# A change to a kernel

A Trainium2 kernel in Tile. Each change is traced through the code before it is run; then its result is given, and at the end why.

## The inputs

From the reference program:

~~~python
kernel_name = 'mk_recurrent_d4_jaxref_r8_c793d5'
~~~

The reference program's inputs, by name, type and shape:

~~~text
L0_attn_x: float32 [8, 512, 128]
L0_attn_Wq: float32 [128, 128]
L0_attn_bq: float32 [128]
L0_attn_Wk: float32 [128, 128]
L0_attn_bk: float32 [128]
L0_attn_Wv: float32 [128, 128]
L0_attn_bv: float32 [128]
L0_attn_Wo: float32 [128, 128]
L0_attn_bo: float32 [128]
L0_ffn_qweights: int32 [6, 128, 128]
L0_ffn_scales: float32 [6, 128, 8]
L0_ffn_biases: float32 [6, 128]
L0_ffn_lora_a: float32 [6, 32, 128]
L0_ffn_lora_b: float32 [6, 128, 32]
L0_ffn_ln_gamma: float32 [3, 128]
L0_ffn_ln_beta: float32 [3, 128]
L1_attn_Wk: float32 [128, 128]
L1_attn_Wv: float32 [128, 128]
L1_attn_Wr: float32 [128, 128]
L1_attn_Wo: float32 [128, 128]
L1_attn_time_decay: float32 [128]
L1_attn_time_first: float32 [128]
L1_attn_time_mix_key: float32 [128]
L1_attn_time_mix_value: float32 [128]
L1_attn_time_mix_receptance: float32 [128]
L1_ffn_router_w: float32 [8, 128]
L1_ffn_expert_bias: float32 [8]
L1_ffn_w1: float32 [8, 256, 128]
L1_ffn_w3: float32 [8, 256, 128]
L1_ffn_w2: float32 [8, 128, 256]
L1_ffn_sw1: float32 [2, 256, 128]
L1_ffn_sw3: float32 [2, 256, 128]
L1_ffn_sw2: float32 [2, 128, 256]
L2_attn_wq: float32 [128, 128]
L2_attn_wk: float32 [128, 128]
L2_attn_wv: float32 [128, 128]
L2_attn_wgq: float32 [128, 64]
L2_attn_wgk: float32 [128, 64]
L2_attn_wgv: float32 [128, 64]
L2_attn_r_out_w: float32 [64, 128]
L2_attn_gate_local_w: float32 [16, 8]
L2_attn_gate_remote_w: float32 [16, 8]
L2_attn_w_out: float32 [128, 128]
L2_ffn_theta: float32 [128, 128]
L2_ffn_phi: float32 [128, 128]
L2_ffn_theta_noise: float32 [128, 128]
L2_ffn_phi_noise: float32 [128, 128]
L3_attn_Wq: float32 [128, 2048]
L3_attn_Wk: float32 [128, 2048]
L3_attn_Wv: float32 [128, 2048]
L3_attn_Wo: float32 [2048, 128]
L3_attn_omega: float32 [16, 32]
L3_attn_mu_raw: float32 [16]
L3_attn_sigma_raw: float32 [16]
L3_attn_eta_raw: float32 [16]
L3_attn_gamma_raw: float32 [16]
L3_attn_tau: float32 [16]
L3_attn_nu_raw: float32 [16]
L3_ffn_ln_gamma: float32 [128]
L3_ffn_ln_beta: float32 [128]
L3_ffn_mu: float32 [128, 16, 16]
L3_ffn_scale: float32 [1]
L3_ffn_w1: float32 [16, 128, 32]
L3_ffn_b1: float32 [16, 32]
L3_ffn_w2: float32 [16, 32, 128]
L3_ffn_b2: float32 [16, 128]
~~~

## The kernel

This version passes the check below. Parts that the changes do not touch are left out, as marked.

~~~python
import math
from contextlib import ExitStack
import concourse.bass as bass
import concourse.tile as tile
from concourse import mybir
from concourse.bass import ts
from concourse.masks import make_identity
F32 = mybir.dt.float32
I32 = mybir.dt.int32
AF = mybir.ActivationFunctionType
ALU = mybir.AluOpType
AX = mybir.AxisListType
PSUM = bass.MemoryType.PSUM
P = 128
B = 8
S = 512
NT = B * S
TB = 512
NTB = NT // TB
NTILE = NT // P
NEG = -1.0e30
EPS = 1e-5
class Net:
    def __init__(self, ctx, tc, ins):
        self.tc = tc
        self.nc = nc = tc.nc
        self.ins = ins
        cp = ctx.enter_context(tc.tile_pool(name="consts", bufs=1))
        self.cp = cp
        self.ident = cp.tile([P, P], F32, tag="ident", name="ident")
        make_identity(nc, self.ident)
        self.ones = cp.tile([P, P], F32, tag="ones", name="ones")
        nc.gpsimd.memset(self.ones, 1.0)
        self.inv_d = cp.tile([P, 1], F32, tag="inv_d", name="inv_d")
        nc.gpsimd.memset(self.inv_d, 1.0 / P)
        self.neg_half = cp.tile([P, 1], F32, tag="neg_half", name="neg_half")
        nc.gpsimd.memset(self.neg_half, -0.5)
        self.cmat = cp.tile([P, P], F32, tag="cmat", name="cmat")
        nc.vector.tensor_scalar(self.cmat, self.ident, -1.0 / P, None, ALU.add)
        self.hm = cp.tile([P, 16], F32, tag="hm", name="hm")
        nc.gpsimd.memset(self.hm, 1.0)
        nc.gpsimd.affine_select(
            out=self.hm, in_=self.hm, compare_op=ALU.is_ge, fill=0.0,
            base=0, pattern=[[-8, 16]], channel_multiplier=1,
        )
# ... lines 46 to 51 stand in the diff
        t = pool.tile(list(src.shape), src.dtype, tag=name, name=name)
        (engine or self.nc.sync).dma_start(t, src)
        return t
    def in_order(self, engine):
        tc = self.tc
        class Ordered:
            def __getattr__(self, name):
                op = getattr(engine, name)
                def call(*args, **kwargs):
                    ins = op(*args, **kwargs)
                    tc.keep_in_program_order(ins)
                    return ins
                return call
        return Ordered()
    def token_sums(self, stat, t, sq, col):
        for k in range(TB // P):
            self.nc.tensor.matmul(
                stat[:, 4 * t + k : 4 * t + k + 1], lhsT=sq[:, ts(k, P)], rhs=col,
                start=True, stop=True,
            )
    def over_rows(self, ps, r, t):
        for k in range(TB // P):
            self.nc.tensor.matmul(
                ps[:, ts(k, P)],
                lhsT=r[:, 4 * t + k : 4 * t + k + 1].to_broadcast([P, P]),
                rhs=self.ident, start=True, stop=True,
            )
    def inv_std(self, pool, stat):
        n = stat.shape[1]
        var = pool.tile([P, n], F32, tag="var", name="var")
        self.nc.vector.tensor_scalar(var, stat, EPS, None, ALU.add)
        r = pool.tile([P, n], F32, tag="rstd", name="rstd")
        self.nc.gpsimd.tensor_tensor(r, var, self.neg_half.to_broadcast([P, n]), ALU.pow)
        return r
    def layer_norm(self, x, xn, gamma=None, beta=None):
        nc, tc = self.nc, self.tc
        with tc.tile_pool(name="ln_s", bufs=3) as sp, tc.tile_pool(
            name="ln_p", bufs=5, space=PSUM
        ) as pp, tc.tile_pool(name="ln_st", bufs=1, space=PSUM) as stp:
            stat = stp.tile([P, NTILE], F32, tag="stat", name="stat")
            def sums(g):
                st = stat[:, 8 * g : 8 * g + 8]
                for t in range(2):
                    cols = ts(2 * g + t, TB)
                    ps = pp.tile([P, TB], F32, tag="ps", name="ps")
                    nc.tensor.matmul(ps, lhsT=self.cmat, rhs=x[:, cols], start=True, stop=True)
                    nc.vector.tensor_copy(xn[:, cols], ps)
                    sq = sp.tile([P, TB], F32, tag="sq", name="sq")
                    nc.scalar.activation(sq, ps, AF.Square)
                    self.token_sums(st, t, sq, self.inv_d)
                return self.inv_std(sp, st)
            def scaled(g, r):
                for t in range(2):
                    cols = ts(2 * g + t, TB)
                    ps = pp.tile([P, TB], F32, tag="ps", name="ps")
                    self.over_rows(ps, r, t)
                    nc.vector.tensor_tensor(xn[:, cols], xn[:, cols], ps, ALU.mult)
                    if gamma is not None:
                        nc.vector.tensor_scalar(
                            xn[:, cols], xn[:, cols], gamma, beta, ALU.mult, ALU.add
                        )
            last = None
            for g in range(NTB // 2):
                r = sums(g)
                if last is not None:
                    scaled(*last)
                last = (g, r)
            scaled(*last)
    def gated_add(self, x, s, g, t, pool):
        nc = self.nc
        sg = pool.tile([P, TB], F32, tag="sg", name="sg")
        nc.scalar.activation(sg, g, AF.Silu)
        pr = pool.tile([P, TB], F32, tag="pr", name="pr")
        nc.vector.tensor_tensor(pr, s[:, ts(t, TB)], sg, ALU.mult)
        nc.gpsimd.tensor_tensor(x[:, ts(t, TB)], x[:, ts(t, TB)], pr, ALU.add)
    def softmax_exp(self, pool, ps, scale, mask, H, K):
        nc = self.nc
        s = pool.tile([P, H, K], F32, tag="sm_s", name="sm_s")
        nc.vector.scalar_tensor_tensor(
            s, ps, scale, mask.unsqueeze(1).to_broadcast([P, H, K]), ALU.mult, ALU.add
        )
        mx = pool.tile([P, H], F32, tag="sm_m", name="sm_m")
        nc.vector.tensor_reduce(mx, s, AX.X, ALU.max)
        nc.gpsimd.tensor_tensor(
            s, s, mx.unsqueeze(2).to_broadcast([P, H, K]), ALU.subtract
        )
        e = pool.tile([P, H, K], F32, tag="sm_e", name="sm_e")
        nc.scalar.activation(e, s, AF.Exp)
        return e
    def window_mask(self, m, W, first):
        nc = self.nc
        nc.gpsimd.memset(m, 0.0)
        for i in range(P // W):
            q = m[i * W : (i + 1) * W, :]
            if first and i == 0:
                nc.gpsimd.affine_select(
                    out=q, in_=q, compare_op=ALU.is_ge, fill=NEG,
                    base=0, pattern=[[-1, 2 * W]], channel_multiplier=1,
                )
                continue
            nc.gpsimd.affine_select(
                out=q, in_=q, compare_op=ALU.is_ge, fill=NEG,
                base=W, pattern=[[-1, 2 * W]], channel_multiplier=1,
            )
            nc.gpsimd.affine_select(
                out=q, in_=q, compare_op=ALU.is_ge, fill=NEG,
                base=-1, pattern=[[1, 2 * W]], channel_multiplier=-1,
            )
def l0_attention(net, xn, s_out):
    nc, tc = net.nc, net.tc
    W, H, HD = 64, 16, 8
    AHEAD = 3
    scale = HD**-0.5
    with ExitStack() as st:
        p1 = st.enter_context(tc.tile_pool(name="a0_1", bufs=1))
        p2 = st.enter_context(tc.tile_pool(name="a0_2", bufs=2))
        p3 = st.enter_context(tc.tile_pool(name="a0_3", bufs=3))
        p5 = st.enter_context(tc.tile_pool(name="a0_5", bufs=AHEAD + 1))
        p_sc = st.enter_context(tc.tile_pool(name="a0_sc", bufs=2, space=PSUM))
        p_t = st.enter_context(tc.tile_pool(name="a0_t", bufs=3, space=PSUM))
        p_av = st.enter_context(tc.tile_pool(name="a0_av", bufs=1, space=PSUM))
        w = net.load(p1, "a0_w")
        bias = net.load(p1, "a0_b")
        masks = []
        for first in (True, False):
# ... lines 177 to 182 stand in the diff
            nc.gpsimd.memset(vw, 1.0)
            vws.append(vw)
        sums = p_av.tile([P, 2, H, HD + 1], F32, tag="av", name="av")
        pe, dve, act, pool = (
            net.in_order(e) for e in (nc.tensor, nc.vector, nc.scalar, nc.gpsimd)
        )
        q, kb, ot = {}, {}, {}
        def project(b):
# ... lines 191 to 210 stand in the diff
            vw = vws[b % 2]
            for w0, n in ((0, 4), (4, 3)):
                ps = p_t.tile([P, 4, P], F32, tag="t", name="ps_v")
                for i in range(n):
                    c0 = b * S + (w0 + i) * W
                    pe.matmul(
# ... lines 217 to 246 stand in the diff
                ALU.mult, ALU.add,
            )
            mx = p5.tile([P, 8], F32, tag="mx", name="mx")
            dve.tensor_reduce(mx, e[u], AX.X, ALU.max)
            pool.tensor_tensor(
                e[u], e[u], mx.unsqueeze(2).to_broadcast([P, 8, 2 * W]), ALU.subtract
            )
        def turned(u):
            pts = []
            for g in range(2):
                tp = p_t.tile([P, 4, P], F32, tag="t", name="tp")
                for j in range(4):
                    pe.transpose(tp[:, j, :], e[u][:, 4 * g + j, :], net.ident)
                pt = p3.tile([P, 4, P], F32, tag="pt", name="pt")
                act.copy(pt, tp)
                pts.append(pt)
            return pts
        def weigh(u, pts):
            b, m, hh = u // U, u // 2 % 4, u % 2
            for g in range(2):
                for j in range(4):
                    h = 8 * hh + 4 * g + j
                    for i in range(2):
                        pe.matmul(
                            sums[i * W : (i + 1) * W, m % 2, h, :],
                            lhsT=pts[g][:, j, ts(i, W)],
                            rhs=vws[b % 2][:, max(2 * m + i - 1, 0), h, :],
                            start=True, stop=True,
                        )
        def norm(u):
            av = sums[:, u // 2 % 2]
            rec = p3.tile([P, H], F32, tag="rec", name="rec")
            dve.reciprocal(rec, av[:, :, HD])
            o = p3.tile([P, H, HD], F32, tag="o", name="o")
            dve.tensor_tensor(
                o, av[:, :, 0:HD], rec.unsqueeze(2).to_broadcast([P, H, HD]), ALU.mult
            )
            return o
        def out_rows(u, o):
            b, m = u // U, u // 2 % 4
            tp = p_t.tile([P, 4, P], F32, tag="t", name="tpo")
            pe.transpose(tp[:, 0, :], o.rearrange("p h d -> p (h d)"), net.ident)
            if m == 0:
                ot[b] = p2.tile([P, S], F32, tag="ot", name="ot")
            act.activation(ot[b][:, ts(m, P)], tp[:, 0, :], AF.Identity, bias=bias[:, 2:3])
        def finish(b):
            ps = p_t.tile([P, S], F32, tag="t", name="ps_o")
            pe.matmul(ps, lhsT=w[:, 3, :], rhs=ot[b], start=True, stop=True)
            dve.tensor_scalar(s_out[:, ts(b, S)], ps, bias[:, 3:4], None, ALU.add)
        N = B * U
        for _ in project(0):
            pass
        for u in range(AHEAD):
            scores(u)
        act.activation(e[0], e[0], AF.Exp)
        act.activation(e[1], e[1], AF.Exp)
        todo = iter(())
        for u in range(N + 2):
            if u < N and u % U == 0 and u // U + 1 < B:
                todo = project(u // U + 1)
            ended = u >= 1 and u <= N and u % 2 == 0
            if u < N:
                pts = turned(u)
            if ended:
                o = norm(u - 1)
# ... lines 312 to 322 left out
def l0_ffn(net, x, xn, s):
    nc, tc = net.nc, net.tc
    with ExitStack() as st:
        p1 = st.enter_context(tc.tile_pool(name="f0_1", bufs=1))
# ... lines 327 to 333 left out
        bias = net.load(p1, "f0_b")
        gb = net.load(p1, "f0_g")
        sc = p1.tile([P, 6, P], F32, tag="sc", name="sc")
        for g in range(8):
            nc.sync.dma_start(
                sc[16 * g : 16 * g + 16, :, :].rearrange("p a b -> p (a b)"),
# ... lines 340 to 344 left out
        nc.vector.tensor_tensor(wt, wt, sc, ALU.mult)
        for i in range(6):
            ps = pp.tile([P, TB], F32, tag="ps", name="ps_l")
# ... lines 348 to 351 left out
        for blk in range(3):
            w0 = wt[:, 2 * blk, :]
            mean = p3.tile([P, 1], F32, tag="mean", name="mean")
            nc.vector.tensor_reduce(mean, w0, AX.X, ALU.add)
            nc.vector.tensor_scalar(mean, mean, 1.0 / P, None, ALU.mult)
            nc.vector.tensor_scalar(w0, w0, mean, None, ALU.subtract)
        ps = pp.tile([P, TB], F32, tag="ps", name="ps_b")
        nc.tensor.matmul(ps[:, 0:6], lhsT=net.cmat, rhs=bias, start=True, stop=True)
# ... lines 360 to 363 left out
        def feed(g):
            cols = slice(2 * g * TB, 2 * g * TB + 2 * TB)
            h = hs[:, cols]
            for blk in range(3):
# ... lines 368 to 371 left out
                for t in range(2):
                    ps = pp.tile([P, TB], F32, tag="ps", name="ps_0")
# ... lines 374 to 380 left out
                    nc.scalar.activation(sq, ps, AF.Square, bias=bc[:, i0 : i0 + 1])
                    net.token_sums(stat, t, sq, net.inv_d)
                r = net.inv_std(p3, stat)
                yield
                for t in range(2):
                    ps = pp.tile([P, TB], F32, tag="ps", name="ps_r")
                    net.over_rows(ps, r, t)
                    nc.vector.tensor_tensor(c[:, ts(t, TB)], c[:, ts(t, TB)], ps, ALU.mult)
                nc.scalar.activation(
                    c, c, AF.Gelu, bias=gb[:, 3 + blk : 4 + blk], scale=gb[:, blk : blk + 1]
                )
                yield
                for t in range(2):
                    ps = pp.tile([P, TB], F32, tag="ps", name="ps_1")
# ... lines 395 to 397 left out
                    nc.vector.scalar_tensor_tensor(
                        h[:, ts(t, TB)], ps, bias[:, i1 : i1 + 1], src[:, ts(t, TB)],
                        ALU.add, ALU.add,
                    )
                yield
        live = []
        for g in range(NTB // 2):
            live.append(feed(g))
# ... lines 406 to 410 left out
def l1_layer(net, x, xn, s_out):
    nc, tc = net.nc, net.tc
    with ExitStack() as st:
        experts = L1Experts(net, st)
        p1 = st.enter_context(tc.tile_pool(name="a1_1", bufs=1))
        p2 = st.enter_context(tc.tile_pool(name="a1_2", bufs=2))
# ... lines 417 to 436 left out
            ps = pp.tile([P, S], F32, tag="ps", name="ps_mix")
# ... lines 438 to 449 left out
        for i in range(2):
            row = []
            for nm, v in (("mx", -1e38), ("num", 0.0), ("den", 0.0)):
                a = p1.tile([P, S + 1], F32, tag=f"{nm}{i}", name=f"{nm}{i}")
                nc.gpsimd.memset(a[:, 0:1], v)
                row.append(a)
            states.append(row)
        def work(tag):
            return p2.tile([P, S], F32, tag=tag, name=tag)
        def attend(b):
            mx, num, den = states[b % 2]
            k, v = work("k"), work("v")
            nc.scalar.copy(k, mixed(0, b))
            nc.scalar.copy(v, mixed(1, b))
            nc.vector.tensor_tensor_scan(
                mx[:, 1 : S + 1], td.to_broadcast([P, S]), k, -1e38, ALU.add, ALU.max
# ... lines 466 to 468 left out
            ex = p2.tile([P, 4, S], F32, tag="ex", name="ex")
# ... lines 470 to 489 left out
            ps = pp.tile([P, S], F32, tag="ps", name="ps_o")
            nc.tensor.matmul(ps, lhsT=w[:, 3, :], rhs=up, start=True, stop=True)
            nc.scalar.copy(s_out[:, ts(b, S)], ps)
# ... lines 493 to 495 left out
class L1Experts:
    E, NE, NH = 8, 10, 2
    def __init__(self, net, st):
        nc, tc = net.nc, net.tc
        self.net = net
        self.p1 = p1 = st.enter_context(tc.tile_pool(name="f1_1", bufs=1))
        self.p2 = st.enter_context(tc.tile_pool(name="f1_2", bufs=2))
# ... lines 503 to 517 left out
    def route(self, xn):
        net, nc, tc, p1, E = self.net, self.net.nc, self.net.tc, self.p1, self.E
# ... lines 520 to 524 left out
        def per_e(a):
            return a.unsqueeze(2).to_broadcast(shp)
        lg = big("lg")
        with tc.tile_pool(name="f1_lg", bufs=1, space=PSUM) as plg:
# ... lines 529 to 533 left out
            nc.vector.tensor_tensor(lg, ps, self.eb.unsqueeze(1).to_broadcast(shp), ALU.add)
        def first_max(a, n):
            m, oh, fr = small(f"m{n}"), big(f"oh{n}"), small(f"fr{n}")
            nc.vector.tensor_reduce(m, a, AX.X, ALU.max)
            nc.vector.tensor_tensor(oh, a, per_e(m), ALU.is_equal)
            nc.vector.tensor_tensor(oh, oh, self.rev.unsqueeze(1).to_broadcast(shp), ALU.mult)
            nc.vector.tensor_reduce(fr, oh, AX.X, ALU.max)
# ... lines 541 to 543 left out
        lg2 = big("lg2")
        nc.vector.scalar_tensor_tensor(lg2, oh1, NEG, lg, ALU.mult, ALU.add)
        m2, oh2 = first_max(lg2, 2)
        g1, g2 = small("g1"), small("g2")
        nc.vector.tensor_tensor(g2, m2, m1, ALU.subtract)
        nc.scalar.activation(g2, g2, AF.Exp)
        nc.vector.tensor_scalar(g1, g2, 1.0, None, ALU.add)
        nc.vector.reciprocal(g1, g1)
        nc.vector.tensor_tensor(g2, g2, g1, ALU.mult)
        nc.vector.tensor_tensor(oh1, oh1, per_e(g1), ALU.mult)
        nc.vector.tensor_tensor(oh2, oh2, per_e(g2), ALU.mult)
        cw = big("cw")
        nc.vector.tensor_tensor(cw, oh1, oh2, ALU.add)
        with tc.tile_pool(name="f1_c", bufs=2, space=PSUM) as p_c:
            for t in range(NTB):
                pc = p_c.tile([P, TB], F32, tag="c", name="ps_cwt")
                for k in range(4):
                    nc.tensor.transpose(pc[0:E, ts(k, P)], cw[:, 4 * t + k, :], net.ident)
                cwt = self.p2.tile([E, TB], F32, tag="cwt", name="cwt")
                nc.vector.tensor_copy(cwt, pc[0:E, :])
                nc.sync.dma_start(self.cwd[t], cwt)
    def open_psum(self, st):
        tc = self.net.tc
        self.p_a = st.enter_context(tc.tile_pool(name="f1_a", bufs=2, space=PSUM))
        self.p_b = st.enter_context(tc.tile_pool(name="f1_b", bufs=2, space=PSUM))
        self.p_y = st.enter_context(tc.tile_pool(name="f1_y", bufs=2, space=PSUM))
    def block(self, x, xn, s, t):
        net, nc, E, NE, NH = self.net, self.net.nc, self.E, self.NE, self.NH
        p3 = self.p3
        cbs = []
        for e in range(E):
            cb = self.pcb.tile([P, TB], F32, tag="cb", name="cb")
            nc.sync.dma_start(cb, self.cwd[t][e].partition_broadcast(P))
            cbs.append(cb)
        xt = xn[:, ts(t, TB)]
        acc = self.p_y.tile([P, TB], F32, tag="y", name="acc")
        for e in range(NE):
            xs = xt
            if e < E:
                xs = cbs[e]
                nc.vector.tensor_tensor(xs, xt, xs, ALU.mult)
            for j in range(NH):
                pa = self.p_a.tile([P, TB], F32, tag="a", name="pa")
                nc.tensor.matmul(
                    pa, lhsT=self.w1[:, e, ts(j, P)], rhs=xt, start=True, stop=True
                )
                pb = self.p_b.tile([P, TB], F32, tag="b", name="pb")
                nc.tensor.matmul(
                    pb, lhsT=self.w3[:, e, ts(j, P)], rhs=xs, start=True, stop=True
                )
                a = p3.tile([P, TB], F32, tag="a", name="a")
                nc.scalar.activation(a, pa, AF.Silu)
                h = p3.tile([P, TB], F32, tag="h", name="h")
                nc.vector.tensor_tensor(h, a, pb, ALU.mult)
                nc.tensor.matmul(
                    acc, lhsT=self.w2[:, e, j, :], rhs=h,
                    start=(e == 0 and j == 0), stop=(e == NE - 1 and j == NH - 1),
                )
        net.gated_add(x, s, acc, t, self.p2)
def l2_attention(net, xn, s_out):
    nc, tc = net.nc, net.tc
    W, H, HD = 32, 16, 8
    LH, LD, NL, CH = 8, 64, 64, 8
    AHEAD = 3
    scale = 1.0 / math.sqrt(HD)
# ... lines 609 to 615 stand in the diff
        p_t = st.enter_context(tc.tile_pool(name="a2_t", bufs=3, space=PSUM))
        p_av = st.enter_context(tc.tile_pool(name="a2_av", bufs=1, space=PSUM))
        w = net.load(p1, "a2_w")
        wg = net.load(p1, "a2_g")
        wr = net.load(p1, "a2_r")
        gate = net.load(p1, "a2_gate")
        wo = net.load(p1, "a2_o")
        gm = p1.tile([P, 2, H, HD], F32, tag="gm", name="gm")
        for i in range(2):
            nc.vector.tensor_scalar(
                gm[:, i, :, :], net.hm.unsqueeze(2).to_broadcast([P, H, HD]),
                gate[:, i : i + 1], None, ALU.mult,
            )
        masks = []
        for first in (True, False):
            m = p1.tile([P, 2 * W], F32, tag=f"mask{first}", name=f"mask{first}")
            net.window_mask(m, W, first)
            masks.append(m)
        lmask = p1.tile([P, S // P, NL], F32, tag="lmask", name="lmask")
        nc.gpsimd.memset(lmask, 0.0)
        nc.gpsimd.affine_select(
            out=lmask, in_=lmask, compare_op=ALU.is_ge, fill=NEG,
            base=0, pattern=[[P, S // P], [-CH, NL]], channel_multiplier=1,
        )
        half = p1.tile([P, 2], F32, tag="half", name="half")
        nc.gpsimd.memset(half, 0.0)
        nc.gpsimd.memset(half[0:64, 0:1], 1.0)
        nc.gpsimd.memset(half[64:128, 1:2], 1.0)
        vws, gvs = [], []
        for i in range(2):
            vw = p1.tile([P, 15 * H // 2, 2, HD + 1], F32, tag=f"vw{i}", name=f"vw{i}")
            nc.vector.tensor_copy(
                vw, half.unsqueeze(1).unsqueeze(3).to_broadcast([P, 15 * H // 2, 2, HD + 1])
            )
            vws.append(vw)
            gv = p1.tile([P, LH // 2, 2, HD + 1], F32, tag=f"gv{i}", name=f"gv{i}")
            nc.vector.tensor_copy(
                gv, half.unsqueeze(1).unsqueeze(3).to_broadcast([P, LH // 2, 2, HD + 1])
            )
            gvs.append(gv)
        sums = p_av.tile([P, 2, H + LH, HD + 1], F32, tag="av", name="av")
        pe, dve, act, pool = (
            net.in_order(e) for e in (nc.tensor, nc.vector, nc.scalar, nc.gpsimd)
        )
        q, kb, gq, gkb, gates, lt, rt, rr = ({} for _ in range(8))
        def psum(name):
            return p_t.tile([P, S], F32, tag="t", name=name)
        def sb(tag, rows=P, pool=p2):
            return pool.tile([rows, S], F32, tag=tag, name=tag)
        def by_halves(out, ps, n):
            dve.tensor_tensor(
                out,
                ps.rearrange("p (n i d) -> p n i d", i=2, d=HD),
                half.unsqueeze(1).unsqueeze(3).to_broadcast([P, n, 2, HD]),
                ALU.mult,
            )
        def project(b):
# ... lines 673 to 692 stand in the diff
            act.copy(q[b], ps)
            yield
            xp = p2.tile([P, NL], F32, tag="xp", name="xp")
            dve.tensor_reduce(xp, xb.rearrange("p (n c) -> p n c", c=CH), AX.X, ALU.add)
            dve.tensor_scalar(xp, xp, 1.0 / CH, None, ALU.mult)
            ps = psum("ps_gq")
            pe.matmul(ps[0:LD, :], lhsT=wg[:, 0, :], rhs=xb, start=True, stop=True)
# ... lines 700 to 707 stand in the diff
                pe.matmul(
# ... lines 709 to 719 stand in the diff
            yield
            for w0 in range(0, 15, 4):
                n = min(4, 15 - w0)
                ps = psum("ps_v")
                for i in range(n):
                    c0 = b * S + (w0 + i) * W
                    for half_at in (0, 64):
                        pe.matmul(
                            ps[half_at : half_at + 2 * W, ts(i, P)],
                            lhsT=xn[:, c0 : c0 + 2 * W], rhs=w[:, 2, :],
                            start=True, stop=True,
                        )
                by_halves(
                    vws[b % 2][:, 8 * w0 : 8 * (w0 + n), :, 0:HD], ps[:, 0 : n * P], 8 * n
                )
                yield
            gates[b] = []
            for i in range(2):
                ps = psum("ps_g")
                pe.matmul(
                    ps, lhsT=gm[:, i, :, :].rearrange("p h d -> p (h d)"), rhs=q[b],
                    start=True, stop=True,
                )
                g = sb(f"gate{i}")
                act.activation(g, ps, AF.Sigmoid)
                gates[b].append(g)
                yield
        U = 6
# ... lines 748 to 773 stand in the diff
            mx = p5.tile([P, 16], F32, tag="mx", name="mx")
            dve.tensor_reduce(mx, a, AX.X, ALU.max)
            pool.tensor_tensor(
                a, a, mx.unsqueeze(2).to_broadcast([P, 16, 2 * W]), ALU.subtract
            )
        def turned(u):
            pts = []
            for d in range(2):
                tp = p_t.tile([P, 4, P], F32, tag="t", name="tp")
                for j in range(4):
                    pe.transpose(
                        tp[:, j, :],
                        e[u][:, d, 2 * j : 2 * j + 2, :].rearrange("p h k -> p (h k)"),
                        net.ident,
                    )
                pt = p3.tile([P, 4, P], F32, tag="pt", name="pt")
                act.copy(pt, tp)
                pts.append(pt)
            return pts
        def weigh(u, pts):
            b, m0, hh = u // U, u // 3 % 2 * 2, u % 3
            for d in range(2):
                for j in range(4):
                    h = 8 * hh + 2 * j
                    if hh == 2:
                        pe.matmul(
                            sums[:, d, h : h + 2, :], lhsT=pts[d][:, j, :],
                            rhs=gvs[b % 2][:, j, :, :], start=True, stop=True,
                        )
                        continue
                    for i in range(4):
                        w0 = max(4 * (m0 + d) + i - 1, 0)
                        pe.matmul(
                            sums[i * W : (i + 1) * W, d, h : h + 2, :],
                            lhsT=pts[d][:, j, ts(i, W)],
                            rhs=vws[b % 2][:, 8 * w0 + 4 * hh + j, :, :],
                            start=True, stop=True,
                        )
        def norm():
            rec = p3.tile([P, 2, H + LH], F32, tag="rec", name="rec")
            dve.reciprocal(rec, sums[:, :, :, HD])
            o = p3.tile([P, 2, (H + LH) * HD], F32, tag="o", name="o")
            for d in range(2):
                dve.tensor_tensor(
                    o[:, d].rearrange("p (h d) -> p h d", d=HD), sums[:, d, :, 0:HD],
                    rec[:, d].unsqueeze(2).to_broadcast([P, H + LH, HD]), ALU.mult,
                )
            return o
        def out_rows(u, o):
            b, m0 = u // U, u // 3 % 2 * 2
            if m0 == 0:
                lt[b], rt[b] = sb("lt"), sb("rt", LD)
            tp = p_t.tile([P, 2, 2, P], F32, tag="t", name="tpo")
            for d in range(2):
                pe.transpose(tp[:, 0, d, :], o[:, d, 0:P], net.ident)
                pe.transpose(tp[0:LD, 1, d, :], o[:, d, P : P + LD], net.ident)
            cols = slice(m0 * P, m0 * P + 2 * P)
            dve.tensor_tensor(
                lt[b][:, cols], gates[b][0][:, cols],
                tp[:, 0].rearrange("p d q -> p (d q)"), ALU.mult,
            )
            act.copy(rt[b][:, cols], tp[0:LD, 1].rearrange("p d q -> p (d q)"))
        def finish(b):
            ps = psum("ps_r")
            pe.matmul(ps, lhsT=wr, rhs=rt[b], start=True, stop=True)
            rr[b] = sb("rr")
            dve.tensor_tensor(rr[b], gates[b][1], ps, ALU.mult)
            pool.tensor_tensor(rr[b], rr[b], lt[b], ALU.add)
            yield
            ps = psum("ps_o")
            pe.matmul(ps, lhsT=wo, rhs=rr[b], start=True, stop=True)
            act.copy(s_out[:, ts(b, S)], ps)
            yield
# ... lines 847 to 887 left out
def cosine(nc, out, ang, half_pi):
    nc.vector.scalar_tensor_tensor(out, ang, -1.0, ang, ALU.mult, ALU.max)
    nc.scalar.activation(out, out, AF.Sin, bias=half_pi, scale=-1.0)
def l2_ffn(net, x, xn, s):
    nc, tc = net.nc, net.tc
    with ExitStack() as st:
        p1 = st.enter_context(tc.tile_pool(name="f2_1", bufs=1))
# ... lines 895 to 906 left out
        for t in range(NTB):
            sqs = []
            for i in range(2):
                ps = pp.tile([P, TB], F32, tag="ps", name="ps")
# ... lines 911 to 915 left out
                sqs.append(sq)
# ... lines 917 to 921 left out
def l3_attention(net, xn, s_out):
    nc, tc = net.nc, net.tc
    H, DH = 16, 64
    NQ = S // P
    PK = P * NQ * (NQ + 1) // 2
# ... lines 927 to 929 left out
    with ExitStack() as st:
        p1 = st.enter_context(tc.tile_pool(name="a3_1", bufs=1))
        pw = st.enter_context(tc.tile_pool(name="a3_w", bufs=2))
        p2 = st.enter_context(tc.tile_pool(name="a3_2", bufs=2))
        p3 = st.enter_context(tc.tile_pool(name="a3_3", bufs=3))
        par = p1.tile([P, 6, H], F32, tag="par", name="par")
# ... lines 936 to 938 left out
        sp = p1.tile([P, 4, H], F32, tag="sp", name="sp")
# ... lines 940 to 942 left out
        nc.scalar.activation(sp, sp, AF.Ln, bias=net.ones[:, 0:1])
        nc.vector.scalar_tensor_tensor(sp, raw, 0.0, sp, ALU.max, ALU.add)
        sig2, eta2, gam2, nu = (sp[:, i, :] for i in range(4))
        def vec(tag):
            return p1.tile([P, H], F32, tag=tag, name=tag)
        mu, nmu, v_e2, v_0, coef = vec("mu"), vec("nmu"), vec("v_e2"), vec("v_0"), vec("coef")
        nc.scalar.activation(mu, par[:, 0, :], AF.Exp, scale=-1.0)
# ... lines 950 to 969 left out
        with tc.tile_pool(name="a3_t", bufs=1) as pt_:
# ... lines 971 to 981 left out
        nc.vector.tensor_copy(
            selc,
            net.ident.rearrange("p (a d) -> p a d", d=32).unsqueeze(2).to_broadcast([P, 4, 4, 32]),
# ... lines 985 to 991 left out
        with tc.tile_pool(name="a3_d", bufs=1) as pd:
            di = pd.tile([P, PK], I32, tag="di", name="di")
            for i in range(NQ):
                cols = slice(off[i], off[i] + w[i])
# ... lines 996 to 1002 left out
        p_s = st.enter_context(tc.tile_pool(name="a3_s", bufs=1, space=PSUM))
# ... lines 1004 to 1011 left out
        class Tables:
            def __init__(self, h):
                self.h, self.hs = h, slice(h, h + 1)
# ... lines 1015 to 1027 left out
            def products(self):
# ... lines 1029 to 1031 left out
                act.copy(self.wvo, ps[:, 0:P])
                for nm, sel, src in (("ct", selc, cos), ("sn", sels, sin)):
# ... lines 1034 to 1040 left out
                    act.copy(t, ps)
# ... lines 1042 to 1051 left out
            def bias(self):
# ... lines 1053 to 1057 left out
        class Pair:
            def __init__(self, n):
                self.h, self.b = 2 * n // B, 2 * n % B
                self.hs = slice(self.h, self.h + 1)
                self.xb = [xn[:, ts(self.b + x, S)] for x in range(2)]
                self.ps, self.r, self.sq = {}, {}, {}
                self.kn, self.qn, self.ek, self.sc = {}, {}, {}, {}
# ... lines 1065 to 1071 left out
            def rotate(self, x):
                ps = self.ps[x]
                ct, sn = (
                    t.unsqueeze(1).to_broadcast([P, 2, S])
# ... lines 1076 to 1082 left out
                r = self.r[x] = p2.tile([P, 2, S], F32, tag="r", name="r")
# ... lines 1084 to 1102 left out
            def key_lengths(self, x):
                kn = p2.tile([P, S], F32, tag="kn", name="kn")
                act.activation(kn, self.kn[x], AF.Identity, bias=k_0[:, self.hs])
                self.kn[x] = kn
            def key_terms(self, x):
                self.ek[x] = p2.tile([P, PK], F32, tag="ek", name="ek")
# ... lines 1109 to 1117 left out
            def scores(self, x):
                sc = self.sc[x] = p_s.tile([P, 3 * S], F32, tag="s", name="sc")
                for i in ORDER:
                    pe.matmul(
                        tile_of(sc, i), lhsT=self.r[x][:, 1, ts(i, P)],
                        rhs=self.r[x][:, 0, 0 : w[i]], start=True, stop=True,
                    )
            def halved(self, x):
                sc = self.sc[x][:, 0:PK]
                dve.scalar_tensor_tensor(sc, sc, -2.0, self.ek[x], ALU.mult, ALU.add)
            def scaled(self, x):
                sc = self.sc[x][:, 0:PK]
                dve.tensor_tensor(sc, sc, self.tables.E, ALU.mult)
            def distances(self, x):
                if x == 0:
                    self.y = p2.tile([P, 2, PK], F32, tag="y", name="y")
                for i in ORDER:
                    dve.scalar_tensor_tensor(
                        tile_of(self.y[:, x], i), tile_of(self.sc[x], i),
# ... lines 1137 to 1142 left out
            def logits(self):
                G = self.tables.G.unsqueeze(1).to_broadcast([P, 2, PK])
                dve.scalar_tensor_tensor(self.y, self.y, coef[:, self.hs], G, ALU.mult, ALU.add)
                self.mx = p2.tile([P, NQ, 2], F32, tag="mx", name="mx")
                self.sm = p2.tile([P, 2, NQ], F32, tag="sm", name="sm")
            def maxima(self, i):
                dve.tensor_reduce(
                    self.mx[:, i, :], tile_of(self.y, i), AX.X, ALU.max, negate=True
                )
            def exps(self, x, i):
# ... lines 1153 to 1155 left out
                act.activation(
                    yi, yi, AF.Exp, bias=self.mx[:, i, x : x + 1],
# ... lines 1158 to 1168 left out
            def keep_values(self, x):
                u = p2.tile([P, NQ, P], F32, tag="u", name="u")
                act.copy(u, self.u[x])
# ... lines 1172 to 1177 left out
            def keep(self, x, part):
                at, n, _ = banks[part]
                if x not in self.at:
                    self.at[x] = p2.tile([P, PK], F32, tag="at", name="at")
                act.copy(self.at[x][:, at : at + n], self.tp[x, part][:, 0:n])
# ... lines 1183 to 1191 left out
            def normalise(self, x):
                into = acc[:, self.b + x]
                o = self.o[x] = (
                    into if self.h == 0 else p2.tile([P, NQ, P], F32, tag="o", name="o")
                )
                if x == 0:
                    r = self.sm[:, x].unsqueeze(2).to_broadcast([P, NQ, P])
                    dve.tensor_tensor(o, self.po[x], r, ALU.mult)
                    return
                for i in ORDER:
                    act.activation(
                        o[:, i, :], self.po[x][:, i, :], AF.Copy, scale=self.sm[:, x, i : i + 1]
# ... lines 1204 to 1208 left out
            def finish(self, x):
# ... lines 1210 to 1212 left out
                act.copy(s_out[:, ts(self.b + x, S)], tp)
        N = H * B // 2
        tables, pairs = {}, {}
        def tables_step(t, part):
            h, k = 2 * t // B + 1, t % (B // 2)
            if t < 0 or h >= H:
# ... lines 1219 to 1231 left out
            elif k == 3 and part == "d":
                tables[h].bias()
        T = tables[0] = Tables(0)
        for part in (T.decay, T.exp, T.squares, T.variances, T.log, T.bias, T.products):
# ... lines 1236 to 1251 left out
        for t in range(-2, N + 3):
# ... lines 1253 to 1263 left out
            if done and done.h == H - 1:
                done.finish(0)
                done.finish(1)
def l3_ffn(net, x, xn, s, out=None):
# ... lines 1268 to 1270 left out
    with ExitStack() as st:
        p1 = st.enter_context(tc.tile_pool(name="f3_1", bufs=1))
        p2 = st.enter_context(tc.tile_pool(name="f3_2", bufs=2))
# ... lines 1274 to 1284 left out
        with tc.tile_pool(name="f3_n", bufs=1, space=PSUM) as pn:
            sq = p2.tile([P, ES], F32, tag="sqm", name="sqm")
# ... lines 1287 to 1289 left out
            nrm = p2.tile([P, ES], F32, tag="nrm", name="nrm")
# ... lines 1291 to 1294 left out
            stat = pn.tile([P, NTILE], F32, tag="st", name="ps_st")
            for t in range(NTB):
                sq = p2.tile([P, TB], F32, tag="sq", name="sq")
# ... lines 1298 to 1305 left out
        with tc.tile_pool(name="f3_l", bufs=2, space=PSUM) as p_l, tc.tile_pool(
            name="f3_t", bufs=2, space=PSUM
        ) as p_t, tc.tile_pool(name="f3_d", bufs=2, space=PSUM) as p_d:
            for b in range(B):
                zt = p2.tile([P, 4, P], F32, tag="zt", name="zt")
# ... lines 1311 to 1314 left out
                nc.scalar.copy(zt, pz)
                for k in range(4):
# ... lines 1317 to 1319 left out
                    l = p2.tile([P, ES], F32, tag="l", name="l")
# ... lines 1321 to 1323 left out
                    mx = p2.tile([P, 2], F32, tag="mx", name="mx")
                    nc.vector.tensor_reduce(mx[:, 0:1], l, AX.X, ALU.max, negate=True)
                    e = p2.tile([P, ES], F32, tag="e", name="e")
                    nc.scalar.activation(
                        e, l, AF.Exp, bias=mx[:, 0:1], accum_out=mx[:, 1:2]
# ... lines 1329 to 1334 left out
                    nc.scalar.copy(comb[:, b, :, ts(k, P)], pt[:, 0:2, :])
                dx = p2.tile([P, 2, 2], F32, tag="dx", name="dx")
                dd = p2.tile([P, 2, S], F32, tag="dd", name="dd")
                nc.vector.tensor_reduce(dx[:, 0, :], lt, AX.X, ALU.max, negate=True)
                for c in range(2):
                    nc.scalar.activation(
                        dd[:, c, :], lt[:, c, :], AF.Exp, bias=dx[:, 0, c : c + 1],
# ... lines 1342 to 1348 left out
                dn = p2.tile([P, 4, 2, P], F32, tag="dn", name="dn")
# ... lines 1350 to 1360 left out
                nc.scalar.copy(slot[:, b, :], ps)
        hid = p1.tile([P, 4, P], F32, tag="hid", name="hid")
        so = p1.tile([P, B, E, SL], F32, tag="so", name="so")
        with tc.tile_pool(name="f3_h", bufs=1, space=PSUM) as p_h, tc.tile_pool(
            name="f3_e", bufs=4, space=PSUM
        ) as p_e:
# ... lines 1367 to 1373 left out
            for g in range(4):
                nc.scalar.activation(
                    hid[:, g, :], ph[:, g, :], AF.Gelu, bias=b1[:, g : g + 1]
# ... lines 1377 to 1390 left out
        with tc.tile_pool(name="f3_o", bufs=2, space=PSUM) as p_o, tc.tile_pool(
            name="f3_ot", bufs=2, space=PSUM
        ) as p_t:
            for b in range(B):
# ... lines 1395 to 1397 left out
                sb = p2.tile([P, 2, P], F32, tag="sb", name="sb")
                nc.vector.tensor_copy(sb, pt)
                ps = p_o.tile([P, S], F32, tag="o", name="ps_o")
                for c in range(2):
                    nc.tensor.matmul(
                        ps, lhsT=sb[:, c, :], rhs=comb[:, b, c, :], start=(c == 0), stop=(c == 1)
                    )
                net.gated_add(x, s, ps, b, p2)
# ... lines 1406 to 1415 left out
        net = Net(ctx, tc, ins)
# ... lines 1417 to 1432 left out
def layouts(i):
# ... lines 1434 to 1441 left out
    a["a0_w"] = stack([l0 + "W" + n for n in "qkvo"], 1, True)
# ... lines 1443 to 1449 left out
    a["a1_w"] = stack([l1 + "W" + n for n in "kvro"])
# ... lines 1451 to 1467 left out
    for n in "qk":
        w = i[l3 + "W" + n].reshape(P, 2, 16, 64).transpose(0, 2, 1, 3)
# ... lines 1470 to 1478 left out
    a["f3_scale"] = i[f3 + "scale"]
# ... lines 1480 to 1499 left out
~~~

## The check

Each version is built for the chip and then run in the instruction-level simulator with its race detector on. The run must end, and the outputs must be finite and agree with the reference within bounds. A version can fail by a data race, a semaphore race, a deadlock, NaN or inf, wrong values, a read of memory that it has not written, or a refusal by the build. The simulator fills memory that was never written with NaN and refuses most reads of bytes that still belong to an earlier tile. Tile gives a tile its slot at its first write; tiles of one tag take their slots in the order in which the code first writes them, while other ready work may be reordered; a deadlock over slots is found when the kernel is built. The race detector takes semaphore waits and drains, with what follows from them, as order. Queue order serves between TensorE's matmuls and transposes, except in the row-tile case below; on another engine it does not order a compute instruction's write after an earlier compute instruction's read, whatever the distance. It also counts as data races, when nothing orders them, two engines on one PSUM bank and 32-partition quadrant, reads included; two matmuls from different row tiles of one tiling mode into one bank and quadrant; and two Pool instructions in which different Q7 cores both read or both write the same 16 partitions, the cores being counted from each operand's start partition. A wait on an engine's compute instruction covers its earlier compute instructions. Most reads of SBUF or PSUM bytes last written under another tensor's name are refused, padding included.

## Change 1, to the kernel above

~~~diff
--- before.py
+++ after.py
@@ -46,6 +46,10 @@
         nc.gpsimd.affine_select(
             out=self.hm, in_=self.hm, compare_op=ALU.is_ge, fill=0.0,
             base=7, pattern=[[8, 16]], channel_multiplier=-1,
+        )
+        self.hm4 = cp.tile([P, 4], F32, tag="hm4", name="hm4")
+        nc.vector.tensor_reduce(
+            self.hm4, self.hm.rearrange("p (g c) -> p c g", c=4), AX.X, ALU.add
         )
     def load(self, pool, name, engine=None):
         src = self.ins[name]
@@ -177,6 +181,8 @@
             m = p1.tile([P, 2 * W], F32, tag=f"mask{first}", name=f"mask{first}")
             net.window_mask(m, W, first)
             masks.append(m)
+        kbias = p1.tile([P, 4], F32, tag="kbias", name="kbias")
+        nc.vector.tensor_scalar(kbias, net.hm4, bias[:, 1:2], None, ALU.mult)
         vws = []
         for i in range(2):
             vw = p1.tile([P, 7, H, HD + 1], F32, tag=f"vw{i}", name=f"vw{i}")
@@ -191,20 +197,16 @@
             xb = xn[:, ts(b, S)]
             ps = p_t.tile([P, S], F32, tag="t", name="ps_k")
             pe.matmul(ps, lhsT=w[:, 1, :], rhs=xb, start=True, stop=True)
-            k = p2.tile([P, S], F32, tag="k", name="k")
-            act.activation(k, ps, AF.Identity, bias=bias[:, 1:2])
-            kb[b] = p2.tile([P, H, S], F32, tag="kb", name="kb")
+            kb[b] = p2.tile([P, 4, S], F32, tag="kb", name="kb")
+            for c in range(4):
+                hm, hb = net.hm4[:, c : c + 1], kbias[:, c : c + 1]
+                if c % 2:
+                    act.activation(kb[b][:, c, :], ps, AF.Identity, scale=hm, bias=hb)
+                else:
+                    dve.tensor_scalar(kb[b][:, c, :], ps, hm, hb, ALU.mult, ALU.add)
             yield
-            def by_head(h0):
-                for h in range(h0, h0 + 4):
-                    hm = net.hm[:, h : h + 1]
-                    if h % 2:
-                        act.activation(kb[b][:, h, :], k, AF.Copy, scale=hm)
-                    else:
-                        dve.tensor_scalar(kb[b][:, h, :], k, hm, None, ALU.mult)
             ps = p_t.tile([P, S], F32, tag="t", name="ps_q")
             pe.matmul(ps, lhsT=w[:, 0, :], rhs=xb, start=True, stop=True)
-            by_head(0)
             q[b] = p2.tile([P, S], F32, tag="q", name="q")
             act.activation(q[b], ps, AF.Identity, bias=bias[:, 0:1])
             yield
@@ -217,30 +219,26 @@
                         ps[:, i, :], lhsT=xn[:, c0 : c0 + P], rhs=w[:, 2, :],
                         start=True, stop=True,
                     )
-                by_head(4 if w0 == 0 else 8)
                 act.copy(
                     vw[:, w0 : w0 + n, :, 0:HD],
                     ps[:, 0:n, :].rearrange("p n (h d) -> p n h d", d=HD),
                 )
                 yield
-            by_head(12)
-            yield
         U = 8
         e = {}
         def scores(u):
             b, m, hh = u // U, u // 2 % 4, u % 2
             sc = p_sc.tile([P, 8, 2 * W], F32, tag="sc", name="sc")
-            for c in range(2):
-                for i in range(2):
-                    n = 2 * m + i
-                    w0 = max(n - 1, 0) * W
-                    h0 = 8 * hh + 4 * c
-                    pe.matmul(
-                        sc[i * W : (i + 1) * W, 4 * c : 4 * c + 4, :],
-                        lhsT=q[b][:, ts(n, W)],
-                        rhs=kb[b][:, h0 : h0 + 4, w0 : w0 + 2 * W],
-                        start=True, stop=True,
-                    )
+            for c, i in ((0, 0), (1, 1), (0, 1), (1, 0)):
+                n = 2 * m + i
+                w0 = max(n - 1, 0) * W
+                rows = slice(64 * hh + 32 * c, 64 * hh + 32 * c + 32)
+                pe.matmul(
+                    sc[i * W : (i + 1) * W, 4 * c : 4 * c + 4, :],
+                    lhsT=q[b][rows, ts(n, W)],
+                    rhs=kb[b][rows, :, w0 : w0 + 2 * W],
+                    start=True, stop=True,
+                )
             e[u] = p5.tile([P, 8, 2 * W], F32, tag="e", name="e")
             dve.scalar_tensor_tensor(
                 e[u], sc, scale, masks[min(m, 1)].unsqueeze(1).to_broadcast([P, 8, 2 * W]),
@@ -609,7 +607,7 @@
     with ExitStack() as st:
         p1 = st.enter_context(tc.tile_pool(name="a2_1", bufs=1))
         p2 = st.enter_context(tc.tile_pool(name="a2_2", bufs=2))
-        kbp = st.enter_context(tc.tile_pool(name="a2_kb", bufs=3))
+        kbp = st.enter_context(tc.tile_pool(name="a2_kb", bufs=2))
         p3 = st.enter_context(tc.tile_pool(name="a2_3", bufs=3))
         p5 = st.enter_context(tc.tile_pool(name="a2_5", bufs=AHEAD + 1))
         p_sc = st.enter_context(tc.tile_pool(name="a2_sc", bufs=2, space=PSUM))
@@ -673,20 +671,14 @@
             xb = xn[:, ts(b, S)]
             ps = psum("ps_k")
             pe.matmul(ps, lhsT=w[:, 1, :], rhs=xb, start=True, stop=True)
-            k = sb("k")
-            act.copy(k, ps)
-            kb[b] = []
-            def by_head(hh):
-                kh = kbp.tile([P, 8, S], F32, tag="kb", name="kb")
-                for h in range(8):
-                    hm = net.hm[:, 8 * hh + h : 8 * hh + h + 1]
-                    if h % 2:
-                        act.activation(kh[:, h, :], k, AF.Copy, scale=hm)
-                    else:
-                        dve.tensor_scalar(kh[:, h, :], k, hm, None, ALU.mult)
-                kb[b].append(kh)
+            kb[b] = kbp.tile([P, 4, S], F32, tag="kb", name="kb")
+            for c in range(4):
+                hm = net.hm4[:, c : c + 1]
+                if c % 2:
+                    act.activation(kb[b][:, c, :], ps, AF.Copy, scale=hm)
+                else:
+                    dve.tensor_scalar(kb[b][:, c, :], ps, hm, None, ALU.mult)
             yield
-            by_head(0)
             ps = psum("ps_q")
             pe.matmul(ps, lhsT=w[:, 0, :], rhs=xb, start=True, stop=True)
             q[b] = sb("q")
@@ -700,8 +692,6 @@
             gq[b] = sb("gq", LD)
             act.copy(gq[b], ps[0:LD, :])
             yield
-            by_head(1)
-            yield
             ps = psum("ps_gk")
             pe.matmul(ps[0:LD, 0:NL], lhsT=wg[:, 1, :], rhs=xp, start=True, stop=True)
             for half_at in (0, 64):
@@ -709,11 +699,11 @@
                     ps[half_at : half_at + NL, NL : NL + LD], lhsT=xp, rhs=wg[:, 2, :],
                     start=True, stop=True,
                 )
-            gkb[b] = p2.tile([LD, LH, NL], F32, tag="gkb", name="gkb")
+            gkb[b] = p2.tile([LD, 4, NL], F32, tag="gkb", name="gkb")
             dve.tensor_tensor(
                 gkb[b],
-                ps[0:LD, 0:NL].unsqueeze(1).to_broadcast([LD, LH, NL]),
-                net.hm[0:LD, 0:LH].unsqueeze(2).to_broadcast([LD, LH, NL]),
+                ps[0:LD, 0:NL].unsqueeze(1).to_broadcast([LD, 4, NL]),
+                net.hm4[0:LD].unsqueeze(2).to_broadcast([LD, 4, NL]),
                 ALU.mult,
             )
             by_halves(gvs[b % 2][:, :, :, 0:HD], ps[:, NL : NL + LD], LH // 2)
@@ -748,26 +738,33 @@
         e = {}
         def scores(u):
             b, m0, hh = u // U, u // 3 % 2 * 2, u % 3
-            sc = p_sc.tile([P, 2, 8, 2 * W], F32, tag="sc", name="sc")
+            sc = p_sc.tile([P, 8, 2, 2 * W], F32, tag="sc", name="sc")
             for d in range(2):
                 m = m0 + d
                 if hh == 2:
-                    pe.matmul(
-                        sc[:, d], lhsT=gq[b][:, ts(m, P)], rhs=gkb[b], start=True, stop=True
-                    )
+                    for c in range(2):
+                        rows = slice(32 * c, 32 * c + 32)
+                        pe.matmul(
+                            sc[:, 4 * c : 4 * c + 4, d, :], lhsT=gq[b][rows, ts(m, P)],
+                            rhs=gkb[b][rows], start=True, stop=True,
+                        )
                     continue
-                for i in range(4):
+                for k in range(8):
+                    i, c = k % 4, (k + k // 4) % 2
                     n = 4 * m + i
                     w0 = max(n - 1, 0) * W
+                    rows = slice(64 * hh + 32 * c, 64 * hh + 32 * c + 32)
                     pe.matmul(
-                        sc[i * W : (i + 1) * W, d], lhsT=q[b][:, ts(n, W)],
-                        rhs=kb[b][hh][:, :, w0 : w0 + 2 * W], start=True, stop=True,
+                        sc[i * W : (i + 1) * W, 4 * c : 4 * c + 4, d, :],
+                        lhsT=q[b][rows, ts(n, W)],
+                        rhs=kb[b][rows, :, w0 : w0 + 2 * W],
+                        start=True, stop=True,
                     )
             e[u] = p5.tile([P, 2, 8, 2 * W], F32, tag="e", name="e")
             for d in range(2):
                 mask = lmask[:, m0 + d, :] if hh == 2 else masks[min(m0 + d, 1)]
                 dve.scalar_tensor_tensor(
-                    e[u][:, d], sc[:, d], scale,
+                    e[u][:, d], sc[:, :, d, :], scale,
                     mask.unsqueeze(1).to_broadcast([P, 8, 2 * W]), ALU.mult, ALU.add,
                 )
             a = e[u].rearrange("p m h k -> p (m h) k")
~~~

### Trace

1. Hunks in order.
- `Net.__init__`: new const tile `hm4` [P,4], a VectorE reduce of `hm` viewed as "p (g c) -> p c g".
- l0 setup: new `kbias` [P,4] = `hm4 * bias[:,1:2]` in `p1`.
- l0 `project`: tile `k` and `by_head` go. `kb[b]` shrinks to [P,4,S] and is written straight from PSUM `ps_k` (tag "t", one bank), by VectorE for c = 0, 2 and ScalarE for c = 1, 3. One `yield` goes.
- l0 `scores`: four matmuls with 32-row operands `rows` into `sc` [P,8,128], two banks.
- l2: `kbp` bufs 3 to 2; `kb[b]` is one [P,4,S] tile written from `ps_k`; one `yield` goes.
- l2: `gkb` becomes [64,4,64], using `hm4[0:LD]`.
- l2 `scores`: `sc` becomes [P,8,2,64]; 32-row matmuls; the mask step reads `sc[:, :, d, :]`.

2. Is `hm4` the right mask? The selects keep p − 8h ≥ 0 and 7 + 8h − p ≥ 0, so `hm[p,h]` = 1 where h = p//8. With h = 4g + c, the sum over g gives `hm4[p,c]` = 1 where (p//8)%4 = c. Partition 0 gives c = 0, 40 gives 1, 127 gives 3. `hm` is written in full before the reduce, and `hm4` is written before `kbias`, `kb` and `gkb` read it.

3. l0 values. `kb[p,c,:]` = ps·hm4 + bias·hm4 = (ps + bias)·hm4, the old masked key. For hh = 0, c = 1 the rows are 32:64, holding heads 4..7; `kb[rows, j]` keeps partitions 32+8j..39+8j, head 4+j, and lands in `sc[:, 4+j]`. For hh = 1, c = 1 the rows are 96:128, heads 12..15, and `weigh` uses h = 8·1 + 4·1 + j. The key window for n = 7 is w0 = 384, ending at 512. The head mapping is unchanged.

4. Two engines read `ps_k`. Is that a bank conflict? VectorE and ScalarE read the same bank and all four quadrants, which the check counts as a race if unordered. They are accesses of one tile by two different engines, and Tile serialises such a same-bank pair within a tensor. The order is a semaphore chain DVE, ACT, DVE, ACT. The four writes go to disjoint `kb[b][:, c, :]`. The operands are legal: one PSUM tensor input, fp32 pointer scalars in SBUF, SBUF output.

5. l0 `scores`, banks and row tiles. A head row is 128 × 4 B = 512 B, so heads 0..3 fill bank A and heads 4..7 bank B. Each output is 4 × 128 = 512 columns, one bank. For hh = 0:
- (0,0): row tile 0, bank A, partitions 0:64.
- (1,1): row tile 32, bank B, 64:128.
- (0,1): row tile 0, bank A, 64:128.
- (1,0): row tile 32, bank B, 0:64.

Each bank receives one row tile per unit. `lhsT` and `rhs` start on the same partition, 0/32/64/96, as the Trainium skill's page "TensorE: Matmul & The Clock Gate" requires of the tile position. All 128 partitions × 8 heads are written before the mask step reads `sc`.

6. Does slot reuse bring different row tiles together? `p_sc` has bufs=2. u = 0, 2, ..., 62 have hh = 0 and u = 1, ..., 63 have hh = 1. Whichever slot a unit gets, the new tile's first write waits for the release of the earlier tile, which follows the VectorE `scalar_tensor_tensor` read, which waited on all four matmuls. That is a semaphore order, whatever the rows.

7. l2 `scores`, hh = 0 or 1. A head now takes 2 × 64 × 4 B = 512 B, so c = 0 is bank A and c = 1 is bank B. Had the old [P,2,8,64] layout stayed, both c would share bank d; the line `sc = p_sc.tile([P, 8, 2, 2 * W]` separates them. The loop gives (i,c) for k = 0..7: (0,0), (1,1), (2,0), (3,1), (0,1), (1,0), (2,1), (3,0). All eight pairs occur once. For hh = 1, bank A only sees rows 64:96 and bank B only rows 96:128, for both d. Each output is 4 × 64 = 256 columns at byte offsets 256·d + 512·j inside one bank, on quadrant i. Last window: m = 3, i = 3, n = 15, w0 = 448, ending at 512.

8. Does `start=True` for d = 1 damage d = 0 in the same bank? The Trainium skill's page "PSUM — Partial Sum Buffer" says a first matmul clears the written-bits of the bank and quadrant but not the data. Every matmul here has `start=True, stop=True`, so nothing accumulates, and d = 0 and d = 1 address disjoint columns. The d = 0 scores remain readable. The VectorE reads of `sc[:, :, d, :]` are traced after all matmuls of both d, touch both banks, and are another engine on the same tile, so Tile orders them after those writes.

9. l2, hh = 2. `gq[b]` is [64,S] and `gkb[b]` is [64,4,64]. Rows 0:32 hold heads 0..3 and go to bank A; rows 32:64 hold heads 4..7 and go to bank B. `hm4[0:64]` picks (p//8)%4, matching j. `lhsT` is [32,128], the output has 128 partitions and 256 columns. `ps[0:LD, 0:NL]` is written by the `wg[:, 1, :]` matmul before `gkb` reads it; that `tensor_tensor` has one PSUM and one SBUF input, both from partition 0. Across units of different hh (u = 0, 1, 2, ..., 47) the release chain of step 6 applies.

10. Pools. In l0 tag "kb" stays in `p2` with bufs=2 and one tile per batch, as before, only smaller. In l2 the old code took two tiles per batch from three slots; now one per batch from two. `kb[b+1]` needs the slot of `kb[b-1]`, whose last readers are the `scores` matmuls of batch b−1. In l0 `project(b+1)` starts at u = 8b, when scores up to 8b + 2 have been traced, so those readers precede it. In l2 `q[b]`, written in the step after `kb[b]`, has two slots and the same readers. The l2 driver loop is left out, so its exact trip is not traced. PSUM use is unchanged: `sc` 2 × 2 banks, `p_t` 3, `sums` 1.

11. Removed blocks and their waits. `by_head` read only SBUF `k`; its waits were on `k` and the `kb` slot. `ps_k` now stays live for four reads instead of one. They are traced before the `yield`, ahead of later users of tag "t", and depend only on the matmul, `hm4`, `kbias` and the `kb` slot, so no cycle forms with three slots. Fewer yields only finish `project` in fewer steps: l0 goes from 5 to 4, l2 loses one. `kb[b]` is complete at the first yield, earlier than before. The l0 `vw` writes stay at yields 3 and 4. In l2 the `gvs`, `vws` and gate writes move one step earlier; Tile orders them after readers traced before them. `gates[b+1]` takes the slot of `gates[b-1]`, last read in `finish(b-1)`, whose place in the left-out driver cannot be checked.

12. Weighing. No certain fault appears. The riskiest new access is the set of matmuls from different row tiles into one `sc` tile; it is closed by `4 * c : 4 * c + 4` mapping each row tile to its own bank, in l2 through the [P,8,2,2W] layout. The two-engine read of `ps_k` is ordered by Tile. Remaining risks are a refusal of the strided 32-row matmul operands and the unseen l2 driver timing. The version is expected to pass.

Verdict before the run: it passes the check (chance of passing: 77 in 100).

### Result

The version passed the check. It also gave the right result on a Trainium2 chip.

## Why change 1 passed

A near version failed with a data race:

~~~text
PsumBankConflict: PSUM bank conflict (core 0): PE WRITE(sc_6686) and the earlier PE WRITE(sc_6686) both use PSUM bank 0, partitions 0-31, and nothing orders them: the earlier instruction is PE instruction #3006 and engine PE is only synchronized with PE instructions through #2997. PSUM collision: two Tensor Engine matmuls from different row tiles (stationary operands at SBUF partitions 0 and 32, tiling mode 32x32) write the same PSUM bank quadrant (partitions 0-31 and 0-31) without ordering. The PE array runs different row tiles of one tiling mode concurrently; on trn2 this is NRT error 1004 (PSUM_COLLISION) at 4 or more fp32 columns per matmul and silently wrong sums at 1-2 columns.
[cut]
~~~

From that version to this one (the hunks that bear on the fault; 2 others are left out):

~~~diff
--- before.py
+++ after.py
@@ -739,11 +739,14 @@
         def scores(u):
             b, m0, hh = u // U, u // 3 % 2 * 2, u % 3
-            sc = p_sc.tile([P, 2, 8, 2 * W], F32, tag="sc", name="sc")
+            sc = p_sc.tile([P, 8, 2, 2 * W], F32, tag="sc", name="sc")
             for d in range(2):
                 m = m0 + d
                 if hh == 2:
-                    pe.matmul(
-                        sc[:, d], lhsT=gq[b][:, ts(m, P)], rhs=gkb[b], start=True, stop=True
-                    )
+                    for c in range(2):
+                        rows = slice(32 * c, 32 * c + 32)
+                        pe.matmul(
+                            sc[:, 4 * c : 4 * c + 4, d, :], lhsT=gq[b][rows, ts(m, P)],
+                            rhs=gkb[b][rows], start=True, stop=True,
+                        )
                     continue
                 for k in range(8):
@@ -753,5 +756,5 @@
                     rows = slice(64 * hh + 32 * c, 64 * hh + 32 * c + 32)
                     pe.matmul(
-                        sc[i * W : (i + 1) * W, d, 4 * c : 4 * c + 4, :],
+                        sc[i * W : (i + 1) * W, 4 * c : 4 * c + 4, d, :],
                         lhsT=q[b][rows, ts(n, W)],
                         rhs=kb[b][rows, :, w0 : w0 + 2 * W],
~~~

The riskiest place was the 32-row score matmuls in `l2_attention`. `rows = slice(64 * hh + 32 * c, ...)` puts c = 0 and c = 1 on different row tiles, and (i, c) covers both values of c for each quadrant i.

The rule is stated by the message and agrees with the Trainium skill's page "PSUM — Partial Sum Buffer": matmuls from different row tiles of one tiling mode must not write one bank and quadrant without ordering. TensorE queue order does not count here.

In the near version `sc` was `[P, 2, 8, 2 * W]`. One d took 8 × 64 × 4 = 2048 B, a whole bank, and c only moved 1024 B inside it. The message reports stationary operands at partitions 0 and 32, mode 32x32, output partitions 0-31. That fits hh = 0, i = 0, likely k = 0 and k = 4.

The passing line `sc = p_sc.tile([P, 8, 2, 2 * W]`, written as `4 * c : 4 * c + 4, d, :`, gives each head 512 B. Four heads fill a bank, so each row tile has its own. The original kernel had the old layout safely, because `lhsT=q[b][:, ts(n, W)]` used all 128 rows. The near version on a chip: not run.

The trace in hindsight. Step 7 decided it: it named the shared bank of the old layout and the line that separates c. Its (i, c) list and offsets recount correctly.

Step 11 has two false phrases, both harmless. "read only SBUF `k`": `by_head` also read `net.hm`. "depend only on the matmul, `hm4`, `kbias` and the `kb` slot": the four reads also wait on one another, as step 4 says, and `in_order` keeps them in program order.

Step 10's "scores up to 8b + 2" rested on left-out driver lines, as did the l2 timing in steps 10 and 11. Step 10's "the same readers" is false for l2, and harmless: the two gate matmuls in `project` also read `q[b]` (`rhs=q[b]`), and they are traced within `project(b)` itself.

The pass settles the open doubts: the strided 32-row operands build, the two-engine `ps_k` read is ordered, and `kbp` with bufs=2 does not deadlock.

To carry over. When a change cuts matmul operands into 32-partition row slices that write one PSUM tile, compute the byte offset of each output and check that no two row tiles of one tiling mode share a 2 KiB bank and quadrant without a wait or an explicit drain between them.
